# A change to a kernel

A Trainium2 kernel in Tile for eight cores. Each change is traced through the code before it is run; then its result is given, and at the end why.

## The inputs

From the reference program:

~~~python
kernel_name = 'mk_conv_preact_d2_conv_nchw64_r2_238195'
~~~

The reference program's inputs, by name, type and shape, before any split over the cores:

~~~text
x: bfloat16 [4, 32, 128, 128]
L0_conv_W_in: bfloat16 [255, 32]
L0_conv_W_dw: bfloat16 [85, 1, 3, 3]
L0_conv_fft_weight: bfloat16 [85, 1, 1, 8, 5]
L0_conv_W_out: bfloat16 [32, 85]
L1_conv_W_in: bfloat16 [255, 32]
L1_conv_W_dw: bfloat16 [85, 1, 3, 3]
L1_conv_fft_weight: bfloat16 [85, 1, 1, 8, 5]
L1_conv_W_out: bfloat16 [32, 85]
~~~

## The kernel

This version passes the check below. Lines that stand in the diff are not repeated here, as marked.

~~~python
import numpy as np
import ml_dtypes
import concourse.bass as bass
import concourse.tile as tile
from contextlib import ExitStack
from concourse import mybir
from concourse.libnrt import get_dma_mask_from_physical, logical_to_physical_core_id, PhysicalAddress
BF = mybir.dt.bfloat16
F32 = mybir.dt.float32
U32 = mybir.dt.uint32
# ... lines 11 to 23 stand in the diff
    for v in range(5):
        for u in range(8):
            if v in (0, 4):
                if u > 4:
                    continue
                ids = [(u, v)] if u in (0, 4) else [(u, v), (8 - u, v)]
            else:
                ids = [(u, v)]
            ph = 2 * np.pi * (u * hh + v * ww) / 8
            c, s = np.cos(ph), np.sin(ph)
            for b in ((c,) if (v in (0, 4) and u in (0, 4)) else (c, s)):
                rows.append((b / np.linalg.norm(b)).reshape(64))
                widx.append(ids)
    F = np.array(rows)
    assert F.shape == (64, 64) and np.allclose(F @ F.T, np.eye(64))
    S = np.zeros((40, 64))
    for f, ids in enumerate(widx):
        for (u, v) in ids:
            S[u * 5 + v, f] += 1.0 / len(ids)
    return F, S
def _consts():
    F, S = _dft()
    A = np.zeros((8, 2, 8, 2, 64))
    for p in range(2):
        A[:, p, :, p, :] = F.reshape(64, 8, 8).transpose(1, 2, 0)
    A = A.reshape(128, 128)
    cb = np.zeros((128, 512))
    cb[:, 0:128] = np.eye(128)
    cb[:, 128:256] = A
    cb[:, 256:384] = A.T
# ... lines 54 to 67 stand in the diff
    pa = PhysicalAddress.from_phys(phys, node_id=arm.node_id_4)
    return dict(pid=pa.pnc, routing_id=pa.rid, dma_engine_mask=get_dma_mask_from_physical(arm.pa.phys, phys))
def _engines(mask):
# ... lines 71 to 368 stand in the diff
~~~

## The check

Each version is built for the chip and then run in the instruction-level simulator with its race detector on. The run must end, and the outputs must be finite and agree with the reference within bounds. A version can fail by a data race, a semaphore race, a deadlock, NaN or inf, wrong values, a read of memory that it has not written, or a refusal by the build. The simulator fills memory that was never written with NaN and refuses most reads of bytes that still belong to an earlier tile. Tile gives a tile its slot at its first write; tiles of one tag take their slots in the order in which the code first writes them, while other ready work may be reordered; a deadlock over slots is found when the kernel is built. The race detector takes semaphore waits and drains, with what follows from them, as order. Queue order serves between TensorE's matmuls and transposes, except in the row-tile case below; on another engine it does not order a compute instruction's write after an earlier compute instruction's read, whatever the distance. It also counts as data races, when nothing orders them, two engines on one PSUM bank and 32-partition quadrant, reads included; two matmuls from different row tiles of one tiling mode into one bank and quadrant; and two Pool instructions in which different Q7 cores both read or both write the same 16 partitions, the cores being counted from each operand's start partition. A wait on an engine's compute instruction covers its earlier compute instructions. Most reads of SBUF or PSUM bytes last written under another tensor's name are refused, padding included.

## Change 1, to the kernel above

~~~diff
--- before.py
+++ after.py
@@ -11,13 +11,9 @@
 AF = mybir.ActivationFunctionType
 ALU = mybir.AluOpType
 HID, DIM = 85, 32
-BASE = 4
-L = BASE + 66 * 128 + 4
 GN_EPS = 1e-5
-SHIFT = (-1, 0, 1)
-ORDER = (3, 0, 1, 2)
 def input_shard_spec():
-    return {"x": (("core_a", "core_b"), None, None, None)}
+    return {"x": (("core_a", "core_b"), None, "hbm", None)}
 def _dft():
     rows, widx = [], []
     hh, ww = np.meshgrid(np.arange(8), np.arange(8), indexing="ij")
@@ -54,14 +50,8 @@
     cb[0:40, 384:448] = S
     cb[0:40, 448:512] = S
     k = np.arange(128)
-    cf = np.zeros((128, 132), np.float32)
-    cf[:, 0:128] = k[:, None] % 32 == k[None, :] % 32
-    cf[:, 128:132] = k[:, None] // 32 == np.arange(4)[None, :]
-    msk = np.zeros((8, 128, 2), np.float32)
-    for r in range(8):
-        msk[r, :, 0] = r % 2
-        msk[r, :, 1] = 1 - r % 2
-    return cb.astype(ml_dtypes.bfloat16), cf, msk
+    cf = (k[:, None] % 32 == k[None, :] % 32).astype(np.float32) / 16384.0
+    return cb.astype(ml_dtypes.bfloat16), cf
 def _peer(arm, r):
     me = arm.logical
     phys = logical_to_physical_core_id(me - me % 8 + r, arm.node_id_4)
@@ -71,298 +61,320 @@
     return bin(mask).count("1")
 def kernel(tc, ins, outs):
     nc = tc.nc
-    cb_np, cf_np, msk_np = _consts()
+    cb_np, cf_np = _consts()
     cb_d = nc.inline_tensor(cb_np, name="cb")
     cf_d = nc.inline_tensor(cf_np, name="cf")
-    msk_d = nc.inline_tensor(msk_np, name="msk")
     x, out = ins["x"], outs[0]
-    pid = nc.sync.partition_id()
-    h = pid % 2
-    POOL = [mybir.EngineType.Pool]
+    ET = mybir.EngineType
     GROUPS = [list(range(8))]
     with ExitStack() as es:
         pool = es.enter_context(tc.sbuf_pool(name="c", bufs=1))
-        work = es.enter_context(tc.sbuf_pool(name="w", bufs=2))
-        psG = es.enter_context(tc.psum_pool(name="pg", bufs=1))
-        psV = es.enter_context(tc.psum_pool(name="pv", bufs=3))
-        psE = es.enter_context(tc.psum_pool(name="pe", bufs=1))
+        work = es.enter_context(tc.sbuf_pool(name="w", bufs=3))
+        psA = es.enter_context(tc.psum_pool(name="pa", bufs=4))
+        psB = es.enter_context(tc.psum_pool(name="pb", bufs=4))
         dram = es.enter_context(tc.tile_pool(name="d", bufs=1, space=bass.MemoryType.DRAM))
-        XC = [pool.tile([128, L], BF, name=f"XC{l}") for l in range(2)]
-        HX = [pool.tile([128, 2, 136], BF, name=f"HX{l}") for l in range(2)]
-        XS = [pool.tile([128, 4, 512], BF, name=f"XS{l}") for l in range(2)]
-        XH = [pool.tile([128, 4, 4, 128], BF, name=f"XH{l}") for l in range(2)]
-        XB0 = pool.tile([128, 4, 512], BF, name="XB0")
-        XB1 = pool.tile([128, 4, 512], BF, name="XB1")
-        xo = pool.tile([128, 2048], BF, name="xo")
+        es.enter_context(tc.manual_schedule(engines={ET.PE, ET.Activation, ET.DVE}))
+        XB0 = pool.tile([128, 2, 1024], BF, name="XB0")
+        XP = [pool.tile([128, 18, 130], BF, name=f"XP{l}") for l in range(2)]
+        XS = [pool.tile([128, 2, 2, 512], BF, name=f"XS{l}") for l in range(2)]
+        XH = [pool.tile([128, 2, 2, 4, 128], BF, name=f"XH{l}") for l in range(2)]
+        HX = [pool.tile([128, 128], BF, name=f"HX{l}") for l in range(2)]
+        st = [pool.tile([128, 2, n], F32, name=f"st{n}") for n in (2, 4)]
+        sx = [pool.tile([128, 2, n], F32, name=f"sx{n}") for n in (2, 4)]
         X2 = pool.tile([128, 4, 512], BF, name="X2")
-        obuf = dram.tile([4, DIM, 128, 128], BF, name="obuf")
+        obuf = [dram.tile([4, DIM, 2, 4, 512], BF, name=f"obuf{q}") for q in range(4)]
         cb = pool.tile([128, 512], BF, name="cbs")
-        cf = pool.tile([128, 132], F32, name="cfs")
+        comb = pool.tile([128, 128], F32, name="cfs")
         msk = pool.tile([128, 2], F32, name="msks")
-        half = x[0, :, bass.ds(h * 64, 64), :]
-        other = x[0, :, bass.ds((1 - h) * 64, 64), :]
-        for j in range(4):
-            k2, hh = j // 2, j % 2
-            nc.sync.dma_start(out=XB0[32 * j:32 * j + 32, :, :].rearrange("c k (r w) -> c (k r) w", w=64),
-                              in_=half[:, 32 * k2:32 * k2 + 32, 64 * hh:64 * hh + 64])
-        nc.sync.dma_start(out=xo[:], in_=other.rearrange("c (q r) w -> q c (r w)", q=4))
+        mhalf = pool.tile([128, 1], F32, name="mhalf")
+        for kr in range(2):
+            nc.sync.dma_start(out=XB0[:, kr, :], in_=x[0, :, :, :].rearrange("c (j k r) w -> k j c (r w)", j=4, k=2)[kr])
         nc.scalar.dma_start(out=cb[:], in_=cb_d[:])
-        nc.scalar.dma_start(out=cf[:], in_=cf_d[:])
-        nc.sync.dma_start(out=msk[:], in_=msk_d[bass.ds(pid, 1), :, :].rearrange("o p f -> (o p) f"))
+        def load(l, q):
+            W_in, W_dw, W_ff, W_out = (ins[f"L{l}_conv_{n}"] for n in ("W_in", "W_dw", "fft_weight", "W_out"))
+            win = pool.tile([HID, 3, DIM], BF, name=f"win{l}")
+            q.dma_start(out=win[:], in_=W_in[:, :].rearrange("(t o) c -> o t c", t=3))
+            wdw = pool.tile([HID, 9], BF, name=f"wdw{l}")
+            q.dma_start(out=wdw[:], in_=W_dw[:, :, :, :].rearrange("o u a b -> o (u a b)"))
+            wff = pool.tile([HID, 40], BF, name=f"wff{l}")
+            q.dma_start(out=wff[:], in_=W_ff[:, :, :, :, :].rearrange("o u t a b -> o (u t a b)"))
+            wou = pool.tile([DIM, HID], BF, name=f"wou{l}")
+            q.dma_start(out=wou[:], in_=W_out[:, :])
+            return win, wdw, wff, wou
+        raw0 = load(0, nc.scalar)
+        nc.sync.dma_start(out=comb[:], in_=cf_d[:])
+        rows_j = x[0, :, :, :].rearrange("c (j r) w -> r j c w", j=4)
+        nc.sync.dma_start(out=XP[0][32:128, 0, 1:129], in_=rows_j[15, 0:3])
+        nc.sync.dma_start(out=XP[0][0:96, 17, 1:129], in_=rows_j[0, 1:4])
+        raw1 = load(1, nc.sync)
         for l in range(2):
             nc.gpsimd.memset(HX[l][:].bitcast(U32), 0)
-            nc.gpsimd.memset(XC[l][96:128, :].bitcast(U32), 0)
-        for g in range(3):
-            d = BASE - SHIFT[g]
-            nc.sync.dma_start(out=XC[0][32 * g:32 * g + 32, d + 128:d + 65 * 128], in_=half.rearrange("c r w -> c (r w)"))
-        for g in range(3):
-            d = BASE - SHIFT[g]
-            nc.sync.dma_start(out=HX[0][32 * g:32 * g + 32, :, d:d + 128], in_=x[0, :, 63:65, :])
+        nc.gpsimd.memset(mhalf[:], -0.5)
         I, A, AT, E = cb[:, 0:128], cb[:, 128:256], cb[:, 256:384], cb[0:40, 384:512]
-        comb, bdm = cf[:, 0:128], cf[:, 128:132]
-        def weights(l):
-            W_in, W_dw, W_ff, W_out = (ins[f"L{l}_conv_{n}"] for n in ("W_in", "W_dw", "fft_weight", "W_out"))
-            win = pool.tile([HID, 3, DIM], BF, name=f"win{l}")
-            nc.scalar.dma_start(out=win[:], in_=W_in[:, :].rearrange("(t o) c -> o t c", t=3))
-            wdw = pool.tile([HID, 9], BF, name=f"wdw{l}")
-            nc.scalar.dma_start(out=wdw[:], in_=W_dw[:, :, :, :].rearrange("o u a b -> o (u a b)"))
-            wff = pool.tile([HID, 40], BF, name=f"wff{l}")
-            nc.scalar.dma_start(out=wff[:], in_=W_ff[:, :, :, :, :].rearrange("o u t a b -> o (u t a b)"))
-            wou = pool.tile([DIM, HID], BF, name=f"wou{l}")
-            nc.scalar.dma_start(out=wou[:], in_=W_out[:, :])
-            stg = pool.tile([HID, 5, 128], BF, name=f"stg{l}")
-            nc.gpsimd.memset(stg[:, 0:3, 96:128], 0.0)
-            for dy in range(3):
-                nc.vector.tensor_tensor(
-                    out=stg[:, dy, 0:96].rearrange("o (d c) -> o d c", d=3),
-                    in0=win[:, 0, :].unsqueeze(1).broadcast_to([HID, 3, DIM]),
-                    in1=wdw[:, 3 * dy:3 * dy + 3].unsqueeze(2).broadcast_to([HID, 3, DIM]), op=ALU.mult)
+        def bank(p=None):
+            return psB.tile([128, 512], F32, name="b")
+        def expand(l, raw):
+            win, wdw, _, _ = raw
+            rep = pool.tile([HID, 3, 4, DIM], BF, name=f"rep{l}")
+            nc.gpsimd.tensor_copy(out=rep[:], in_=win[:].unsqueeze(2).broadcast_to([HID, 3, 4, DIM]))
+            dia = pool.tile([HID, 9, HID], BF, name=f"dia{l}")
+            nc.gpsimd.tensor_tensor(out=dia[:], in0=I[0:HID, 0:HID].unsqueeze(1).broadcast_to([HID, 9, HID]),
+                                    in1=wdw[:].unsqueeze(2).broadcast_to([HID, 9, HID]), op=ALU.mult)
+            return rep, dia
+        def weights(l, raw, exp):
+            _, _, wff, wou = raw
+            rep, dia = exp
+            lt = [rep[:, t].rearrange("o g c -> o (g c)") for t in range(3)]
+            r = {}
+            pt = bank()
             for t in range(2):
-                nc.vector.tensor_copy(out=stg[:, 3 + t, :].rearrange("o (g c) -> o g c", g=4),
-                                      in_=win[:, 1 + t, :].unsqueeze(1).broadcast_to([HID, 4, DIM]))
-            r = {}
-            r["wc"] = pool.tile([128, 3, HID], F32, name=f"wc{l}")
-            pt = psV.tile([128, 512], F32, name="cv")
-            for dy in range(3):
-                nc.tensor.matmul(pt[:, HID * dy:HID * dy + HID], stg[:, dy, :], I[0:HID, 0:HID], start=True, stop=True)
-            nc.scalar.activation(out=r["wc"][:], in_=pt[:, 0:3 * HID].rearrange("p (d o) -> p d o", d=3), func=AF.Copy)
-            pt = psV.tile([128, 512], F32, name="cv")
-            for t in range(2):
-                nc.tensor.matmul(pt[:, HID * t:HID * t + HID], stg[:, 3 + t, :], I[0:HID, 0:HID], start=True, stop=True)
+                nc.tensor.matmul(pt[:, HID * t:HID * t + HID], lt[1 + t], I[0:HID, 0:HID], start=True, stop=True)
             nc.tensor.matmul(pt[0:HID, 200:200 + DIM], wou[:], I[0:DIM, 0:DIM], start=True, stop=True)
             nc.tensor.matmul(pt[0:40, 240:240 + HID], wff[:], I[0:HID, 0:HID], start=True, stop=True)
-            r["wf"] = pool.tile([128, 4, HID], F32, name=f"wf{l}")
-            nc.vector.tensor_tensor(out=r["wf"][:], in0=pt[:, 0:HID].unsqueeze(1).broadcast_to([128, 4, HID]),
-                                    in1=bdm.unsqueeze(2).broadcast_to([128, 4, HID]), op=ALU.mult)
-            r["wg"] = pool.tile([128, HID], F32, name=f"wg{l}")
-            nc.scalar.activation(out=r["wg"][:], in_=pt[:, HID:2 * HID], func=AF.Copy)
+            r["wfg"] = pool.tile([128, 2, HID], F32, name=f"wfg{l}")
+            nc.scalar.activation(out=r["wfg"][:], in_=pt[:, 0:2 * HID].rearrange("p (t o) -> p t o", t=2), func=AF.Copy)
+            wft = pool.tile([40, HID], BF, name=f"wft{l}")
+            nc.vector.tensor_copy(out=wft[:], in_=pt[0:40, 240:240 + HID])
             r["wo"] = pool.tile([HID, DIM], BF, name=f"wo{l}")
             nc.vector.tensor_copy(out=r["wo"][:], in_=pt[0:HID, 200:200 + DIM])
-            wft = pool.tile([40, HID], BF, name=f"wft{l}")
-            nc.vector.tensor_copy(out=wft[:], in_=pt[0:40, 240:240 + HID])
-            pt = psV.tile([128, 512], F32, name="cv")
+            r["wc"] = pool.tile([128, 9, HID], F32, name=f"wc{l}")
+            for t0, n in ((0, 6), (6, 3)):
+                pt = bank()
+                nc.tensor.matmul(pt[:, 0:n * HID], lt[0], dia[:, t0:t0 + n].rearrange("o t k -> o (t k)"), start=True, stop=True)
+                nc.scalar.activation(out=r["wc"][:, t0:t0 + n], in_=pt[:, 0:n * HID].rearrange("p (t o) -> p t o", o=HID), func=AF.Copy)
+            pt = bank()
             nc.tensor.matmul(pt[:, 0:HID], E, wft[:], start=True, stop=True)
             r["wr"] = pool.tile([128, HID], F32, name=f"wr{l}")
-            nc.scalar.activation(out=r["wr"][:], in_=pt[:, 0:HID], func=AF.Copy)
+            nc.vector.tensor_copy(out=r["wr"][:], in_=pt[:, 0:HID])
             r["dc"] = pool.tile([HID, 1], F32, name=f"dc{l}")
             nc.vector.tensor_copy(out=r["dc"][:], in_=wff[:, 0:1])
             return r
-        mhalf = pool.tile([128, 1], F32, name="mhalf")
-        nc.gpsimd.memset(mhalf[:], -0.5)
-        def mean_ex2(st, name):
-            mv = pool.tile([128, 2], F32, name="mv" + name)
-            nc.vector.bn_aggr(out=mv[:], in_=st[:].rearrange("p k s -> p (k s)"))
-            sums = pool.tile([128, 2], F32, name="sm" + name)
-            nc.vector.tensor_copy(out=sums[:, 0:1], in_=mv[:, 0:1])
-            nc.vector.scalar_tensor_tensor(out=sums[:, 1:2], in0=mv[:, 0:1], scalar=mv[:, 0:1], in1=mv[:, 1:2], op0=ALU.mult, op1=ALU.add)
-            return sums
-        def affine(l, w, sums, inv_n):
-            ps = psE.tile([128, 512], F32, name="e1")
-            for i, s_ in enumerate(sums):
-                nc.tensor.matmul(ps[:, 0:2], comb, s_[:], start=(i == 0), stop=(i == len(sums) - 1))
+        def exchange(l, edges):
+            n = 2 + 2 * l
+            with tc.collective(replica_groups=GROUPS, shared_outs=[sx[l][:], HX[l][:]], sems=2, stream=f"pair{l}") as cc:
+                for arm in tc.SwitchCoreId([ET.Pool]):
+                    rank = arm.logical % 8
+                    t = _peer(arm, rank ^ 1)
+                    e = _engines(t["dma_engine_mask"])
+                    if l == 0:
+                        nc.gpsimd.memset(msk[:, 0:1], float(rank % 2))
+                        nc.gpsimd.memset(msk[:, 1:2], float(1 - rank % 2))
+                    for src, dst in edges(rank % 2):
+                        cc.remote_dma(dst, src, remote_sem=cc.sems[0], **t)
+                    cc.remote_dma(sx[l][:], st[l][:], remote_sem=cc.sems[1], **t)
+                    cc.wait_inc(cc.sems[1], e, acquire=[sx[l][:]])
+                    cc.wait_inc(cc.sems[0], len(edges(rank % 2)) * e, acquire=[HX[l][:]])
+        def affine(l, w):
+            n = 2 + 2 * l
+            ps = bank()
+            nc.tensor.matmul(ps[:, 0:2 * n], comb[:], st[l][:].rearrange("p a n -> p (a n)"), start=True, stop=False)
+            nc.tensor.matmul(ps[:, 0:2 * n], comb[:], sx[l][:].rearrange("p a n -> p (a n)"), start=False, stop=True)
             m = pool.tile([128, 2], F32, name=f"mm{l}")
-            nc.vector.tensor_scalar(out=m[:], in0=ps[:, 0:2], scalar1=inv_n, scalar2=None, op0=ALU.mult)
+            nc.vector.tensor_reduce(out=m[:], in_=ps[:, 0:2 * n].rearrange("p (a n) -> p a n", a=2), axis=mybir.AxisListType.X, op=ALU.add)
             v = pool.tile([128, 2], F32, name=f"vv{l}")
-            nc.vector.scalar_tensor_tensor(out=v[:, 0:1], in0=m[:, 0:1], scalar=m[:, 0:1], in1=m[:, 1:2], op0=ALU.mult, op1=ALU.subtract)
-            nc.vector.tensor_scalar(out=v[:, 1:2], in0=v[:, 0:1], scalar1=-1.0, scalar2=0.0, op0=ALU.mult, op1=ALU.max)
-            nc.vector.tensor_scalar(out=v[:, 1:2], in0=v[:, 1:2], scalar1=GN_EPS, scalar2=None, op0=ALU.add)
+            nc.vector.scalar_tensor_tensor(out=v[:, 0:1], in0=m[:, 0:1], scalar=m[:, 0:1], in1=m[:, 1:2], op0=ALU.mult, op1=ALU.subtract, reverse1=True)
+            nc.vector.tensor_scalar(out=v[:, 1:2], in0=v[:, 0:1], scalar1=0.0, scalar2=GN_EPS, op0=ALU.max, op1=ALU.add)
             s = pool.tile([128, 1], F32, name=f"sc{l}")
             nc.gpsimd.tensor_tensor(out=s[:], in0=v[:, 1:2], in1=mhalf[:], op=ALU.pow)
-            wf = pool.tile([128, 4, HID], BF, name=f"wfe{l}")
-            nc.vector.tensor_scalar(out=wf[:], in0=w["wf"][:], scalar1=s[:], scalar2=None, op0=ALU.mult)
+            mhl = pool.tile([128, 2], BF, name=f"mhl{l}")
+            nc.vector.tensor_scalar(out=mhl[:, 0:1], in0=m[:, 0:1], scalar1=-1.0, scalar2=None, op0=ALU.mult)
+            nc.vector.scalar_tensor_tensor(out=mhl[:, 1:2], in0=m[:, 0:1], scalar=-1.0, in1=mhl[:, 0:1], op0=ALU.mult, op1=ALU.subtract)
             wg = pool.tile([128, HID], BF, name=f"wge{l}")
-            nc.scalar.activation(out=wg[:], in_=w["wg"][:], func=AF.Copy, scale=s[:])
-            wc = pool.tile([128, 3, HID], BF, name=f"wce{l}")
-            nc.scalar.activation(out=wc[:], in_=w["wc"][:], func=AF.Copy, scale=s[:])
-            mm = pool.tile([128, 2], F32, name=f"mp{l}")
-            nc.vector.tensor_tensor(out=mm[:], in0=m[:, 0:1].broadcast_to([128, 2]), in1=msk[:], op=ALU.mult)
-            for i, slot in ((0, 0), (1, 65)):
-                nc.vector.tensor_scalar(out=XC[l][0:96, BASE + 128 * slot:BASE + 128 * slot + 128], in0=HX[l][0:96, i, BASE:BASE + 128],
-                                        scalar1=msk[0:96, i:i + 1], scalar2=mm[0:96, 1 - i:2 - i], op0=ALU.mult, op1=ALU.add)
-            xv = XC[l][:, BASE:BASE + 66 * 128].rearrange("p (r w) -> p r w", w=128)
-            for p0, c0 in ((0, 0), (64, 127)):
-                nc.vector.tensor_copy(out=xv[p0:p0 + 32, :, c0:c0 + 1], in_=m[p0:p0 + 32, 0:1].unsqueeze(1).broadcast_to([32, 66, 1]))
-            mhl = pool.tile([128, 2], BF, name=f"mhl{l}")
-            nc.vector.tensor_copy(out=mhl[:, 0:1], in_=m[:, 0:1])
-            nc.vector.tensor_tensor(out=mhl[:, 1:2], in0=m[:, 0:1], in1=mhl[:, 0:1], op=ALU.subtract)
-            pb = psE.tile([128, 512], F32, name="e1")
-            nc.tensor.matmul(pb[0:HID, 0:2], wg[0:32, :], mhl[0:32, :], start=True, stop=True)
-            nc.tensor.matmul(pb[0:HID, 2:4], wf[0:32, 0, :], mhl[0:32, :], start=True, stop=True)
-            for dy in range(3):
-                nc.tensor.matmul(pb[0:HID, 4:6], wc[:, dy, :], mhl[:], start=(dy == 0), stop=(dy == 2))
-            bb = pool.tile([HID, 6], F32, name=f"bb{l}")
-            nc.vector.tensor_scalar(out=bb[:], in0=pb[0:HID, 0:6], scalar1=-1.0, scalar2=None, op0=ALU.mult)
-            b3 = pool.tile([HID, 3], F32, name=f"b3{l}")
-            nc.vector.tensor_tensor(out=b3[:], in0=bb[:].rearrange("p (a b) -> p a b", b=2)[:, :, 0],
-                                    in1=bb[:].rearrange("p (a b) -> p a b", b=2)[:, :, 1], op=ALU.add)
-            bc = pool.tile([HID, 1], F32, name=f"bc{l}")
-            nc.vector.scalar_tensor_tensor(out=bc[:], in0=b3[:, 1:2], scalar=w["dc"][:], in1=b3[:, 2:3], op0=ALU.mult, op1=ALU.add)
-            return dict(w, wfe=wf, wge=wg, wce=wc, bg=b3[:, 0:1], bc=bc)
-        def transform(l, kk):
-            p0 = psV.tile([128, 512], F32, name="cv")
+            nc.scalar.activation(out=wg[:], in_=w["wfg"][:, 1], func=AF.Copy, scale=s[:])
+            wf = pool.tile([128, HID], BF, name=f"wfe{l}")
+            nc.vector.tensor_scalar(out=wf[:], in0=w["wfg"][:, 0], scalar1=s[:], scalar2=None, op0=ALU.mult)
+            wc = pool.tile([128, 9, HID], BF, name=f"wce{l}")
+            nc.scalar.activation(out=wc[:, 0:4], in_=w["wc"][:, 0:4], func=AF.Copy, scale=s[:])
+            nc.vector.tensor_scalar(out=wc[:, 4:9], in0=w["wc"][:, 4:9], scalar1=s[:], scalar2=None, op0=ALU.mult)
+            mp = pool.tile([128, 2], F32, name=f"mp{l}")
+            nc.gpsimd.tensor_tensor(out=mp[:], in0=m[:, 0:1].broadcast_to([128, 2]), in1=msk[:], op=ALU.mult)
+            for i, p0, row in ((0, 0, 0), (1, 96, 17)):
+                nc.gpsimd.tensor_scalar(out=XP[l][p0:p0 + 32, row, 1:129], in0=HX[l][p0:p0 + 32, :],
+                                        scalar1=msk[p0:p0 + 32, i:i + 1], scalar2=mp[p0:p0 + 32, 1 - i:2 - i], op0=ALU.mult, op1=ALU.add)
+            nc.gpsimd.tensor_copy(out=XP[l][:, :, 0:130:129], in_=m[:, 0:1].unsqueeze(1).broadcast_to([128, 18, 2]))
+            return dict(w, wfe=wf, wge=wg, wce=wc, mhl=mhl, m=m)
+        def gate_bias(l, w):
+            pb = psA.tile([128, 512], F32, name="cv")
+            for i in range(2):
+                nc.tensor.matmul(pb[0:HID, 0:1], w["wge"][0:32, :], w["mhl"][0:32, i:i + 1], start=(i == 0), stop=(i == 1), tile_position=(0, 0))
+            w["bg"] = pool.tile([HID, 1], F32, name=f"bg{l}")
+            nc.vector.tensor_copy(out=w["bg"][:], in_=pb[0:HID, 0:1])
+        def conv_bias(l, w):
+            pb = psA.tile([128, 512], F32, name="cv")
+            for i in range(2):
+                nc.tensor.matmul(pb[0:HID, 0:1], w["wfe"][0:32, :], w["mhl"][0:32, i:i + 1], start=(i == 0), stop=(i == 1), tile_position=(0, 0))
+            for t in range(9):
+                for i in range(2):
+                    nc.tensor.matmul(pb[0:HID, 1:2], w["wce"][0:32, t, :], w["mhl"][0:32, i:i + 1],
+                                     start=(t == 0 and i == 0), stop=(t == 8 and i == 1), tile_position=(0, 0))
+            w["bc"] = pool.tile([HID, 1], F32, name=f"bc{l}")
+            pc = pool.tile([HID, 2], F32, name=f"pc{l}")
+            nc.vector.tensor_copy(out=pc[:], in_=pb[0:HID, 0:2])
+            nc.vector.scalar_tensor_tensor(out=w["bc"][:], in0=pc[:, 0:1], scalar=w["dc"][:], in1=pc[:, 1:2], op0=ALU.mult, op1=ALU.add)
+        def transform(l, kr, hh):
+            p0 = bank()
             for s in range(4):
-                nc.tensor.matmul(p0[:, 128 * s:128 * s + 128], XS[l][:, kk, 128 * s:128 * s + 128], I, start=True, stop=True)
+                nc.tensor.matmul(p0[:, 128 * s:128 * s + 128], XS[l][:, kr, hh, 128 * s:128 * s + 128], I, start=True, stop=True)
             xt = work.tile([128, 4, 128], BF, name="xt")
             nc.scalar.activation(out=xt[:].rearrange("p s n -> p (s n)"), in_=p0[:], func=AF.Copy)
-            p1 = psV.tile([128, 512], F32, name="cv")
+            p1 = bank()
             for s in range(4):
                 nc.tensor.matmul(p1[:, 128 * s:128 * s + 128], xt[:, s, :], A, start=True, stop=True)
-            nc.scalar.activation(out=XH[l][:, kk].rearrange("p s n -> p (s n)"), in_=p1[:], func=AF.Copy)
-        def mix(l, w, kk):
+            nc.scalar.activation(out=XH[l][:, kr, hh].rearrange("p s n -> p (s n)"), in_=p1[:], func=AF.Copy)
+        def mix(l, w, kr, hh):
+            pts = [bank() for _ in range(4)]
+            for s in range(4):
+                for j in range(4):
+                    nc.tensor.matmul(pts[j][:, HID * s:HID * s + HID], XH[l][32 * j:32 * j + 32, kr, hh, s, :], w["wfe"][32 * j:32 * j + 32, :],
+                                     start=True, stop=True, tile_position=(32 * j, 0))
             v2 = work.tile([128, 4, 4, HID], BF, name="v2")
-            for s in range(4):
-                pt = psE.tile([128, 512], F32, name="e1")
-                nc.tensor.matmul(pt[:, 0:4 * HID], XH[l][:, kk, s, :], w["wfe"][:].rearrange("p j o -> p (j o)"), start=True, stop=True)
-                nc.vector.tensor_tensor(out=v2[:, s], in0=pt[:, 0:4 * HID].rearrange("p (j o) -> p j o", j=4),
+            for j in range(4):
+                nc.vector.tensor_tensor(out=v2[:, j], in0=pts[j][:, 0:4 * HID].rearrange("p (s o) -> p s o", s=4),
                                         in1=w["wr"][:].unsqueeze(1).broadcast_to([128, 4, HID]), op=ALU.mult)
             return v2
-        def gate(l, w, kk):
-            gt = psG.tile([128, 4, 512], F32, name="gt")
-            for j in range(4):
-                nc.tensor.matmul(gt[0:HID, j, :], w["wge"][32 * j:32 * j + 32, :], XS[l][32 * j:32 * j + 32, kk, :],
-                                 start=True, stop=True, tile_position=(32 * j, 0))
-            ge = work.tile([HID, 4, 512], BF, name="ge")
-            for i in range(2):
-                nc.scalar.activation(out=ge[:, 2 * i:2 * i + 2, :], in_=gt[0:HID, 2 * i:2 * i + 2, :], func=AF.Gelu, bias=w["bg"])
-            return ge
-        def conv(l, w, kk, v2, ge):
-            xv = XC[l][:, BASE:BASE + 66 * 128].rearrange("p (r s w) -> p s r w", s=8, w=16)
+        def gate(l, w, g, ge, pair):
+            a, b = g
+            pts = {j: bank() for j in pair}
+            for j in pair:
+                P = slice(32 * j, 32 * j + 32)
+                rhs = XS[0][P, a, b, :] if l == 0 else XP[1][P, 1 + 8 * a + 4 * b:5 + 8 * a + 4 * b, 1:129]
+                o = pts[j][0:HID, :] if l == 0 else pts[j][0:HID, :].rearrange("p (r w) -> p r w", w=128)
+                nc.tensor.matmul(o, w["wge"][P, :], rhs, start=True, stop=True, tile_position=(32 * j, 0))
+            for j in pair:
+                nc.scalar.activation(out=ge[:, j, :], in_=pts[j][0:HID, :], func=AF.Gelu, bias=w["bg"][:])
+        def conv(l, w, g, cvs, taps):
+            a, b = g
+            for t in taps:
+                dy, dx = t // 3, t % 3
+                for j in range(4):
+                    P = slice(32 * j, 32 * j + 32)
+                    if l == 0:
+                        rhs = XP[0][P, 8 * a + dy:8 * a + dy + 8, 64 * b + dx:64 * b + dx + 64].rearrange("p r (s w) -> p s r w", w=16)
+                        o = cvs[j][0:HID, :].rearrange("p (s r w) -> p s r w", s=4, w=16)
+                    else:
+                        rhs = XP[1][P, 8 * a + 4 * b + dy:8 * a + 4 * b + dy + 4, dx:dx + 128]
+                        o = cvs[j][0:HID, :].rearrange("p (r w) -> p r w", w=128)
+                    nc.tensor.matmul(o, w["wce"][P, t, :], rhs, start=(t == 0), stop=False, tile_position=(32 * j, 0))
+        def inverse(l, w, g, cvs, v2s, ge):
+            a, b = g
             fu = work.tile([HID, 4, 512], BF, name="fu")
             for j in range(4):
-                k, hh = 4 * (j // 2) + kk, j % 2
-                cv = psV.tile([128, 512], F32, name="cv")
-                cvv = cv[0:HID, :].rearrange("p (s r w) -> p s r w", s=4, w=16)
-                for dy in range(3):
-                    nc.tensor.matmul(cvv, w["wce"][:, dy, :], xv[:, 4 * hh:4 * hh + 4, 8 * k + dy:8 * k + dy + 8, :],
-                                     start=(dy == 0), stop=False)
-                for s in range(4):
-                    nc.tensor.matmul(cv[0:HID, 128 * s:128 * s + 128], v2[:, s, j, :], AT, start=False, stop=(s == 3))
-                nc.vector.scalar_tensor_tensor(out=fu[:, j, :], in0=cv[0:HID, :], scalar=w["bc"][:], in1=ge[:, j, :], op0=ALU.add, op1=ALU.mult)
+                if l == 0:
+                    for s in range(4):
+                        nc.tensor.matmul(cvs[j][0:HID, 128 * s:128 * s + 128], v2s[0][:, j, s, :], AT, start=False, stop=(s == 3))
+                else:
+                    o = cvs[j][0:HID, :].rearrange("p (r s w) -> p s r w", s=8, w=16)
+                    for s in range(8):
+                        nc.tensor.matmul(o[:, s], v2s[s // 4][:, j, s % 4, :], AT[:, 64 * b:64 * b + 64], start=False, stop=(s == 7))
+                if j % 2 == 0:
+                    nc.vector.scalar_tensor_tensor(out=fu[:, j, :], in0=cvs[j][0:HID, :], scalar=w["bc"][:], in1=ge[:, j, :], op0=ALU.add, op1=ALU.mult)
+                else:
+                    tm = work.tile([HID, 512], BF, name="tm")
+                    nc.scalar.activation(out=tm[:], in_=cvs[j][0:HID, :], func=AF.Identity, bias=w["bc"][:])
+                    nc.vector.tensor_tensor(out=fu[:, j, :], in0=tm[:], in1=ge[:, j, :], op=ALU.mult)
             return fu
-        st1 = pool.tile([128, 4, 6], F32, name="st1")
-        def finish0(w, kk, fu):
-            po = psV.tile([128, 512], F32, name="cv")
+        def wout(l, w, q, g, fu):
+            a, b = g
+            po = bank()
             for j in range(4):
                 nc.tensor.matmul(po[32 * j:32 * j + 32, :], w["wo"][:], fu[:, j, :], start=True, stop=True, tile_position=(0, 32 * j))
-            nc.vector.tensor_tensor(out=XS[1][:, kk, :], in0=po[:], in1=XS[0][:, kk, :], op=ALU.add)
-            nc.gpsimd.tensor_copy(out=XB1[:, kk, :].rearrange("p (r s w) -> p s r w", s=4, w=16),
-                                  in_=XS[1][:, kk, :].rearrange("p (s r w) -> p s r w", s=4, w=16))
-            nc.vector.bn_stats(out=st1[:, kk, :], in_=XS[1][:, kk, :])
-            for j in range(4):
-                k2, hh = j // 2, j % 2
-                for g in range(3):
-                    d = BASE - SHIFT[g]
-                    row = 1 + 32 * k2 + 8 * kk
-                    dst = XC[1][32 * g:32 * g + 32, d:d + 66 * 128].rearrange("p (r w) -> p r w", w=128) if d + 66 * 128 <= L else None
-                    nc.sync.dma_start(out=dst[:, row:row + 8, 64 * hh:64 * hh + 64],
-                                      in_=XB1[32 * j:32 * j + 32, kk, :].rearrange("p (r w) -> p r w", w=64))
-        def finish1(w, kk, fu):
-            po = psV.tile([128, 512], F32, name="cv")
-            for j in range(4):
-                k2, rh = j // 2, j % 2
-                nc.tensor.matmul(po[32 * j:32 * j + 32, :].rearrange("p (r s w) -> p r s w", r=4, s=8), w["wo"][:],
-                                 fu[:, 2 * k2:2 * k2 + 2, :].rearrange("p h (s r w) -> p r (h s) w", s=4, w=16)[:, 4 * rh:4 * rh + 4],
-                                 start=True, stop=False, tile_position=(0, 32 * j))
-                for hh in range(2):
-                    jj = 2 * k2 + hh
-                    nc.tensor.matmul(po[32 * j:32 * j + 32, :].rearrange("p (r h s w) -> p r h s w", r=4, h=2, s=4)[:, :, hh],
-                                     I[:, 32 * jj:32 * jj + 32],
-                                     XS[1][:, kk, :].rearrange("p (s r w) -> p r s w", s=4, w=16)[:, 4 * rh:4 * rh + 4],
-                                     start=False, stop=(hh == 1), tile_position=(0, 32 * j))
-            nc.scalar.activation(out=X2[:, kk, :], in_=po[:], func=AF.Copy)
-        w0 = weights(0)
-        st0 = pool.tile([128, 8, 6], F32, name="st0")
-        for kk in range(4):
-            nc.vector.bn_stats(out=st0[:, kk, :], in_=XB0[:, kk, :])
-        for kk in ORDER:
-            nc.gpsimd.tensor_copy(out=XS[0][:, kk, :].rearrange("p (s r w) -> p s r w", s=4, w=16),
-                                  in_=XB0[:, kk, :].rearrange("p (r s w) -> p s r w", s=4, w=16))
-        for kk in range(4):
-            nc.vector.bn_stats(out=st0[:, 4 + kk, :], in_=xo[:, 512 * kk:512 * kk + 512])
-        for kk in ORDER:
-            transform(0, kk)
-        w0 = affine(0, w0, [mean_ex2(st0, "0")], 0.25)
-        def layer(l, w, finish):
+            if l == 0:
+                nc.vector.scalar_tensor_tensor(out=XS[1][:, a, b, :], in0=po[:], scalar=1.0, in1=XS[0][:, a, b, :], op0=ALU.mult, op1=ALU.add,
+                                               accum_out=st[1][:, 0, q:q + 1])
+                jk = work.tile([128, 512], BF, name="jk")
+                nc.scalar.activation(out=jk[:], in_=XS[1][:, a, b, :], func=AF.Square, accum_out=st[1][:, 1, q:q + 1])
+                strips = XS[1][:, a, b, :].rearrange("p (s r w) -> p r s w", s=4, w=16)
+                nc.gpsimd.tensor_copy(out=XP[1][:, 1 + 8 * a:9 + 8 * a, 1 + 64 * b:65 + 64 * b].rearrange("p r (s w) -> p r s w", w=16), in_=strips)
+                if a == 0:
+                    nc.sync.dma_start(out=XP[1][0:96, 17, 1 + 64 * b:65 + 64 * b], in_=strips[32:128, 0])
+                else:
+                    nc.sync.dma_start(out=XP[1][32:128, 0, 1 + 64 * b:65 + 64 * b], in_=strips[0:96, 7])
+            else:
+                nc.vector.tensor_tensor(out=X2[:, q, :].rearrange("p (r w) -> p r w", w=128), in0=po[:].rearrange("p (r w) -> p r w", w=128),
+                                        in1=XP[1][:, 1 + 8 * a + 4 * b:5 + 8 * a + 4 * b, 1:129], op=ALU.add)
+                nc.sync.dma_start(out=out[0, :, 0:64, :].rearrange("c (j q r) w -> q j c (r w)", j=4, q=4)[q], in_=X2[:, q, :])
+        G = ((0, 0), (0, 1), (1, 0), (1, 1))
+        def layer(l, w, fill, tail):
+            new = lambda n: work.tile([HID, 4, 512], BF, name=n)
+            ge = new("ge")
+            gate(l, w, G[0], ge, (0, 1))
+            gate_bias_done = None
+            v2 = {}
+            v2[0] = mix(l, w, *G[0])
+            gate(l, w, G[0], ge, (2, 3))
+            if l == 1:
+                v2[1] = mix(l, w, *G[1])
+            conv_bias(l, w)
             prev = None
-            for kk in ORDER:
-                ge = gate(l, w, kk)
-                v2 = mix(l, w, kk)
-                fu = conv(l, w, kk, v2, ge)
-                finish(w, kk, fu)
-                if l == 0:
-                    if prev is not None:
-                        transform(1, prev)
-                    prev = kk
-            if l == 0:
-                transform(1, prev)
-        layer(0, w0, finish0)
-        w1 = weights(1)
-        sums1 = mean_ex2(st1, "1")
-        sxr = pool.tile([128, 2], F32, name="sxr")
-        hx = HX[1]
-        with tc.collective(replica_groups=GROUPS, shared_outs=[sxr[:], hx[:]], sems=2, stream="pair") as cc:
-            for arm in tc.SwitchCoreId(POOL):
-                rank = arm.logical % 8
-                t = _peer(arm, rank ^ 1)
-                n = _engines(t["dma_engine_mask"])
-                kk, k2, r, slot = (3, 1, 7, 0) if rank % 2 == 0 else (0, 0, 0, 1)
-                for hh in range(2):
-                    j = 2 * k2 + hh
-                    for g in range(3):
-                        d = BASE - SHIFT[g] + 64 * hh
-                        cc.remote_dma(hx[32 * g:32 * g + 32, slot, d:d + 64], XB1[32 * j:32 * j + 32, kk, 64 * r:64 * r + 64],
-                                      remote_sem=cc.sems[0], **t)
-                cc.remote_dma(sxr[:], sums1[:], remote_sem=cc.sems[1], **t)
-                cc.wait_inc(cc.sems[0], 6 * n, acquire=[hx[:]])
-                cc.wait_inc(cc.sems[1], n, acquire=[sxr[:]])
-        w1 = affine(1, w1, [sums1, sxr], 0.125)
-        layer(1, w1, finish1)
-        def rows(b, hf, kk):
-            v = obuf[b].rearrange("c (f k g t r) w -> f g k t c (r w)", f=2, k=2, g=4, t=2)
-            return v[hf, kk]
-        with tc.collective(replica_groups=GROUPS, shared_outs=[obuf[:]], sems=4, stream="gather") as cc:
-            for arm in tc.SwitchCoreId(POOL):
+            for q, g in enumerate(G):
+                nxt = q + 1 < 4
+                k = q + 1 + l
+                if k < 4:
+                    v2[k] = mix(l, w, *G[k])
+                cvs = [psA.tile([128, 512], F32, name="cv") for _ in range(4)]
+                conv(l, w, g, cvs, range(0, 4))
+                if nxt:
+                    gn = new("ge")
+                    gate(l, w, G[q + 1], gn, (0, 1))
+                conv(l, w, g, cvs, range(4, 7))
+                if nxt:
+                    gate(l, w, G[q + 1], gn, (2, 3))
+                conv(l, w, g, cvs, range(7, 9))
+                fu = inverse(l, w, g, cvs, [v2[q]] if l == 0 else [v2[2 * g[0]], v2[2 * g[0] + 1]], ge)
+                if prev is not None:
+                    wout(l, w, q - 1, G[q - 1], prev)
+                for f in fill[q]:
+                    f()
+                prev = fu
+                if nxt:
+                    ge = gn
+            wout(l, w, 3, G[3], prev)
+            for f in tail:
+                f()
+        exp0 = expand(0, raw0)
+        for kr in range(2):
+            jk = work.tile([128, 1024], BF, name="jq")
+            nc.scalar.activation(out=jk[:], in_=XB0[:, kr, :], func=AF.Square, accum_out=st[0][:, 1, kr:kr + 1])
+            nc.vector.tensor_copy(out=XS[0][:, kr].rearrange("p h (s r w) -> p r (h s) w", s=4, w=16),
+                                  in_=XB0[:, kr, :].rearrange("p (r s w) -> p r s w", s=8, w=16))
+            jk = work.tile([128, 1024], BF, name="jr")
+            nc.vector.tensor_scalar(out=jk[:], in0=XB0[:, kr, :], scalar1=1.0, scalar2=0.0, op0=ALU.mult, op1=ALU.add, accum_out=st[0][:, 0, kr:kr + 1])
+            nc.gpsimd.tensor_copy(out=XP[0][:, 1 + 8 * kr:9 + 8 * kr, 1:129], in_=XB0[:, kr, :].rearrange("p (r w) -> p r w", w=128))
+        exchange(0, lambda odd: [(XB0[0:32, 0, 0:128], HX[0][96:128, :])] if odd else [(XB0[96:128, 1, 896:1024], HX[0][0:32, :])])
+        w0 = weights(0, raw0, exp0)
+        transform(0, 0, 0)
+        transform(0, 0, 1)
+        w0 = affine(0, w0)
+        exp1 = expand(1, raw1)
+        gate_bias(0, w0)
+        box = {}
+        def prep1():
+            box["w"] = weights(1, raw1, exp1)
+        T = lambda l, g: (lambda: transform(l, *g))
+        layer(0, w0, [[T(0, G[2])], [T(0, G[3])], [prep1, T(1, G[0])], [T(1, G[1])]], [])
+        def edges1(odd):
+            return [(XP[1][0:32, 1, 1:129], HX[1][96:128, :])] if odd else [(XP[1][96:128, 16, 1:129], HX[1][0:32, :])]
+        exchange(1, edges1)
+        transform(1, *G[2])
+        w1 = affine(1, box["w"])
+        gate_bias(1, w1)
+        transform(1, *G[3])
+        layer(1, w1, [[]] * 4, [])
+        with tc.collective(replica_groups=GROUPS, shared_outs=[o[:] for o in obuf], sems=4, stream="gather") as cc:
+            for arm in tc.SwitchCoreId([ET.Pool]):
                 rank = arm.logical % 8
                 if rank:
                     t = _peer(arm, 0)
-                    for q, kk in enumerate(ORDER):
-                        cc.remote_dma(rows(rank // 2, rank % 2, kk), X2[:, kk, :], remote_sem=cc.sems[q], **t)
+                    for q in range(4):
+                        cc.remote_dma(obuf[q][rank // 2, :, rank % 2].rearrange("c j n -> j c n"), X2[:, q, :], remote_sem=cc.sems[q], **t)
                 else:
-                    cc.wait_entry_barrier(synchronizes=[obuf[:]])
                     tot = 0
                     for r in range(1, 8):
                         src = logical_to_physical_core_id(arm.logical + r, arm.node_id_4)
                         tot += _engines(get_dma_mask_from_physical(src, arm.pa.phys))
-                    for q, kk in enumerate(ORDER):
-                        for k2 in range(2):
-                            for rh in range(2):
-                                j = 2 * k2 + rh
-                                r0 = 32 * k2 + 8 * kk + 4 * rh
-                                nc.gpsimd.dma_start(out=out[0, :, r0:r0 + 4, :].rearrange("c r w -> c (r w)"), in_=X2[32 * j:32 * j + 32, kk, :])
-                    for q, kk in enumerate(ORDER):
-                        cc.wait_inc(cc.sems[q], tot, acquire=[obuf[:]])
-                        src = obuf[:].rearrange("b c (f g r) w -> (b c) f g (r w)", f=4, g=4)[:, :, kk, :]
-                        dst = out[:, :, :, :].rearrange("b c (f g r) w -> (b c) f g (r w)", f=4, g=4)[:, :, kk, :]
-                        nc.gpsimd.dma_start(out=dst[:, 2:4], in_=src[:, 2:4]) if False else None
-                        nc.gpsimd.dma_start(out=dst[0:32, 2:4], in_=src[0:32, 2:4])
+                    for q in range(4):
+                        cc.wait_inc(cc.sems[q], tot, acquire=[obuf[q][:]])
+                        dst = out[:, :, :, :].rearrange("b c (f j q r) w -> q (b c) (f j) (r w)", f=2, j=4, q=4)[q]
+                        src = obuf[q][:].rearrange("b c f j n -> (b c) (f j) n")
                         nc.gpsimd.dma_start(out=dst[32:128], in_=src[32:128])
+                        nc.gpsimd.dma_start(out=dst[0:32, 4:8], in_=src[0:32, 4:8])
~~~

### Trace

1. The diff, hunk by hunk.
   - Constants and spec: `BASE`, `L`, `SHIFT` and `ORDER` go, and `x` is sharded as `"hbm"`.
   - `_consts`: the mask table goes. `cf` becomes a 128x128 averaging matrix divided by 16384.
   - Pools: `work` gets `bufs=3`. PSUM becomes `psA` (4 slots, tag `cv`) and `psB` (4 slots, tag `b`). `tc.manual_schedule(engines={ET.PE, ET.Activation, ET.DVE})` is added.
   - Buffers: `XP` [128,18,130] with a halo, `XS`, `XH`, `HX`, `st`, `sx`, and four `obuf`.
   - Weights: `load`, `expand` and `weights`, with `rep` and `dia` built on Pool.
   - `exchange`: runs once per layer with 2 semaphores.
   - `affine`, `gate_bias` and `conv_bias`: rewritten.
   - `mix`, `gate`, `conv`, `inverse`, `wout`, `layer`: row-tiled matmuls in the first three, software-pipelined.
   - Gather: four `obuf`, waits on four semaphores, and per-quarter output DMAs.

2. PSUM capacity. Each tile is [128,512] F32, which is 2 KiB or one bank. 4 + 4 = 8 banks, exactly the 8 the Trainium skill's PSUM page gives. The build has room.

3. Do different row tiles meet in one bank? `mix` sends row tile j to `pts[j]`, `gate` gives each j its own `pts[j]`, and `conv` gives each j `cvs[j]`. In `conv_bias` every matmul uses `tile_position=(0, 0)`. `wout` varies the column tile only, with outputs on partitions 32j. The PSUM page's row-tile hazard is not met inside these loops.

4. Does a second `start` clear another group? In `conv_bias`, column 0 finishes both its matmuls before column 1's `start`. In `mix`, each `start=True, stop=True` output stands alone. In `inverse`, the matmuls add with `start=False` after `conv` began with `start=(t == 0)` over all 512 columns, so accumulation is sound.

5. Is the halo written before it is read? Rows 1..16 of `XP[0]` come from the Pool copy. Row 0 partitions 32:128 and row 17 partitions 0:96 come by DMA. Row 0 partitions 0:32 and row 17 partitions 96:128 come from `HX`. Columns 0 and 129 come from the step-129 copy. For `XP[1]`, `wout` writes rows 1..16 and both DMA strips for b = 0 and 1. Every element has a writer.

6. Exchange count: one edge each way, waited as `len(edges(rank % 2)) * e`, and one statistics transfer waited as `e`. These agree. The two uses carry different streams, `pair0` and `pair1`.

7. Layer 0 slots of tag `v2`. `v2[0]` is written before the loop; at q the code mixes k = q+1 and `inverse` reads `[v2[q]]`. Two are live at once against 3 slots. That closes for layer 0.

8. Layer 1 slots of tag `v2`. Before the loop, `v2[0]` and, by `if l == 1:`, `v2[1]` are mixed. With `k = q + 1 + l`, trip q=0 mixes `v2[2]` and trip q=1 mixes `v2[3]`; trips 2 and 3 mix nothing. The read is `[v2[2 * g[0]], v2[2 * g[0] + 1]]`: q=0 and q=1 have g[0]=0 and read `v2[0]` and `v2[1]`; q=2 and q=3 read `v2[2]` and `v2[3]`. So at q=1 slots 0, 1 and 2 hold `v2[0]`, `v2[1]` and `v2[2]`. The first two are live until the q=1 `inverse`, the third until the q=3 `inverse`. Four tiles want three slots. Is this only a delay, or a cycle?

9. Walk trip q=1 of layer 1 in code order.
   - PE `mix(l, w, *G[3])`: `pts = [bank() for _ in range(4)]`, and 16 matmuls write all four `b` slots.
   - DVE: the first `nc.vector.tensor_tensor(out=v2[:, j], ...)` is the first write of `v2[3]`. It needs a free `v2` slot, so it needs `v2[0]` or `v2[1]` released, so it needs PE's q=1 `inverse` matmuls. Until it runs, none of the four `b` banks is read out.
   - PE `conv(..., range(0, 4))`: the `cv` slots come from q=0's `inverse` evacuation, which stands earlier on DVE and ACT, so these run.
   - PE `gate(l, w, G[q + 1], gn, (0, 1))` with `nxt` true: two new `bank()` tiles of tag `b`. All four slots are held by the `mix` tiles that DVE has not read, so PE waits for DVE.
   - PE `inverse` for q=1 comes after that gate, after taps 4..6, the second gate and taps 7..8.
   
   DVE waits on PE's `inverse`; PE waits, before `inverse`, on DVE's `v2` write. The cycle closes.

10. Could another slot rescue it? `v2[2]` is read only in q=2 and q=3, later still. `psA` slots do not serve tag `b`. Layer 0's `v2` tiles were released before layer 1 and do not count among the live ones; they only rotate the numbering. ScalarE takes no part in reading the `mix` banks.

11. Could reordering rescue it? The q=1 `inverse` matmuls need only the conv taps and `v2[0..1]`, so hoisting them above the gate would free the slots. `manual_schedule` names PE, Activation and DVE, and on its face keeps these engines in code order, which is the order used in step 9. The definition is not printed; the name and the pipelined placement of `fill` carry that reading. Under code order the cycle does not depend on timing.

12. Is q=0 of layer 1 also stuck? There `v2[2]` takes the third slot, once layer 0's tiles are released by inverses that precede on PE. DVE evacuates the four `b` banks and the gate proceeds. Only q=1 blocks.

13. Remaining places, briefly. `fu`, `ge` and `tm` with 3 slots need at most two live. SBUF growth is small: `XP` is 4680 bytes per layer per partition. The gather gives each `obuf[q]` its own semaphore and acquire, and rank 0 writes only its `out` rows 64..127 from `obuf`, apart from `X2`'s rows 0..63.

14. Weighing. The accumulation, halo and exchange suspicions closed. The slot cycle in layer 1 at q=1, three `v2` buffers against four tiles with all four `b` banks held, is met when the kernel is built and is independent of timing under code order. The forecast is a deadlock over slots.

Verdict before the run: it deadlocks (chance of passing: 9 in 100).

### Result

The version deadlocked.

~~~text
concourse.bass_interp.DeadlockException: Deadlock detected!
Tile v2_6221 (needed by I-6222, InstTensorTensor from kernel.py::232) is waiting for a slot of tag 'v2' (without tag= or offset=, a tile's tag is its name) of pool 'w' (bufs=3); all of that tag's slots are held by v2_6021, v2_6052, v2_6102.
Tile b_6247 (needed by I-6249, InstMatmult from kernel.py::242) is waiting for a slot of tag 'b' (without tag= or offset=, a tile's tag is its name) of pool 'pb' (bufs=4); all of that tag's slots are held by b_6201, b_6202, b_6203, b_6204.
If the tiles on a line above must be live at the same time, raise bufs= for their tag or give some of them another tag.
Core 0, ins I-6223, InstTensorTensor from kernel.py::232 deadlocked waiting for instruction I-6222, InstTensorTensor from kernel.py::232 to start in instruction I-6223
Core 0, ins I-6224, InstTensorTensor from kernel.py::232 deadlocked waiting for instruction I-6223, InstTensorTensor from kernel.py::232 to start in instruction I-6224
Core 0, ins I-6250, InstMatmult from kernel.py::242 deadlocked waiting for instruction I-6249, InstMatmult from kernel.py::242 to start in instruction I-6250
Core 0, ins I-6251, InstActivation from kernel.py::244 deadlocked waiting for instruction I-6249, InstMatmult from kernel.py::242 to complete in instruction I-6251
Core 0, ins I-6252, InstActivation from kernel.py::244 deadlocked waiting for instruction I-6250, InstMatmult from kernel.py::242 to complete in instruction I-6252
Core 0, ins I-6252, InstActivation from kernel.py::244 deadlocked waiting for instruction I-6251, InstActivation from kernel.py::244 to start in instruction I-6252
Core 0, ins I-6253, InstMatmult from kernel.py::257 deadlocked waiting for instruction I-6250, InstMatmult from kernel.py::242 to start in instruction I-6253
Core 0, ins I-6254, InstMatmult from kernel.py::257 deadlocked waiting for in
~~~

## Trying a fix

Steps 8 and 9 found this: v2_6221 is layer 1's fourth mix, v2_6021, v2_6052 and v2_6102 hold the three slots, and gate's b_6247 waits on b_6201 to b_6204. A repair must supply a fourth slot; a tag per `kr` keeps the early mixing.

~~~diff
--- before.py
+++ after.py
@@ -228,5 +228,5 @@
                     nc.tensor.matmul(pts[j][:, HID * s:HID * s + HID], XH[l][32 * j:32 * j + 32, kr, hh, s, :], w["wfe"][32 * j:32 * j + 32, :],
                                      start=True, stop=True, tile_position=(32 * j, 0))
-            v2 = work.tile([128, 4, 4, HID], BF, name="v2")
+            v2 = work.tile([128, 4, 4, HID], BF, name=f"v2{kr}")
             for j in range(4):
                 nc.vector.tensor_tensor(out=v2[:, j], in0=pts[j][:, 0:4 * HID].rearrange("p (s o) -> p s o", s=4),
~~~

Each tag now holds the two mixes of one `kr` in three slots, so the fourth mix of layer 1 never waits for the q=1 inverse and its four banks are read out. The price is three more slots of 2720 bytes, 8160 bytes per partition, which SBUF should hold. The main risk is a fault the deadlock hid, such as a race between the Pool halo writes in `affine`, one of which starts at partition 96, and full-width Pool copies. Chance of passing: 62 in 100.

The patched version was refused by the build.

~~~text
ValueError: After the barrier signal I-6524 (kernel.py:363), a core can reach the end of the program without waiting for the barrier (by arm 4 of any switch_core_id). On that path, issue one of the tc.collective's transfers or signals, or call its wait_entry_barrier.
~~~

### A second try, on top of the first

The slot deadlock is gone and the build now gets to a fault that it hid. Line 363, counted back from line 380 where the second hunk of the diff ends, is the `with tc.collective(` of stream `gather`. Arms with a nonzero rank issue `cc.remote_dma`, which meets the entry barrier. The rank 0 arm only calls `cc.wait_inc`, which executes nothing here, and local DMAs. Change 1 removed that arm's `cc.wait_entry_barrier(synchronizes=[obuf[:]])`, so its path ends without the wait; arm 4 is likely one of rank 0. The repair has to put the wait back, now over the list of four `obuf` tiles. A transfer or signal would also serve the message, but rank 0 has nothing to send. In `exchange` every arm sends, so it lacks nothing.

~~~diff
--- before.py
+++ after.py
@@ -369,4 +369,5 @@
                         cc.remote_dma(obuf[q][rank // 2, :, rank % 2].rearrange("c j n -> j c n"), X2[:, q, :], remote_sem=cc.sems[q], **t)
                 else:
+                    cc.wait_entry_barrier(synchronizes=[o[:] for o in obuf])
                     tot = 0
                     for r in range(1, 8):
~~~

The wait gives the rank 0 arm the missing path through the barrier, in the form that the passing version used, with the list widened to the four `obuf` tiles. It adds no count, so the totals on the four semaphores stay as they are. The remaining risk lies in what the simulation has not yet reached: a race around the Pool halo writes or the exchanges, or values out of bounds. That keeps the chance moderate. Chance of passing: 66 in 100.

The patched version passed the check.

The run confirms the slot count by `kr` and the restored barrier wait; the first try ran the new tag alone and the build then reported no slot deadlock, no run tested the wait alone, and the version was not run on a chip. Both faults are cured, for 8160 more bytes per partition, and the early mixing stays. "A repair must supply a fourth slot" is false: mixing `v2[3]` at q=2 needs three. Line 380 ends the third hunk, not "the second hunk". "arm 4 is likely one of rank 0" stays a guess.

## Why change 1 failed

The rule of the first fault comes from the message: a tile waits for a slot of its tag, and here, under `manual_schedule`, an instruction waits for its predecessor on the engine to start. Before the change nothing was mixed ahead: each trip of `layer` made one `v2` tile and `conv` used it up in that trip, so two slots were enough.

The second fault has its rule in the build's refusal: after a collective's barrier signal, no core may reach the end of the program by an arm of a `switch_core_id` without waiting for the barrier, by one of the collective's transfers or signals or by `wait_entry_barrier`. `cc.wait_inc` does not count as one. The removed line had given rank 0 that wait.

On a chip. The build stops while the instructions are being ordered, so no program exists and nothing reaches a chip.

The trace in hindsight. The forecast was right. Steps 8 and 9 decided it; the message does not name the trip, which follows from the code.

Step 13 is false where it says "rank 0 writes only its `out` rows 64..127 from `obuf`". `dst[32:128]` also writes every row of the other three batch entries from `obuf`.

Step 11 rested on a guess about `manual_schedule`. I-6253, a matmul of `conv` that needs no `b` slot, waits for I-6250 of `gate` to start, which bears out code order on TensorE there.

Steps 1 and 13 passed over the removed `cc.wait_entry_barrier(synchronizes=[obuf[:]])`. The first try's run shows that its absence is a fault of its own, which the deadlock had hidden. The patched version restores the wait over all four `obuf` tiles and passes.

To carry over. When a software-pipelined loop produces a tagged tile ahead of its use, count the live tiles of each layer variant against `bufs`, and follow what a stalled producer keeps held in the other pool that its consumer's engine needs first. When a change drops a barrier wait, check that each arm still meets the barrier by some other call.
